# Cross-attention kernel: initial weight loads regrouped across queues, context-key replication issued as fewer broadcast DMAs, and the per-channel spread computed in a fused form

A Trainium2 kernel in raw Bass, reviewed for correctness before it was run.

## The reference

~~~python
import numpy as np
import jax
import jax.numpy as jnp
def _softmax(x, axis=-1):
    return jax.nn.softmax(x, axis=axis)
def _gelu(x):
    return jax.nn.gelu(x, approximate=True)
def _silu(x):
    return jax.nn.silu(x)
def _sigmoid(x):
    return jax.nn.sigmoid(x)
def _layernorm(x, axis=-1, eps=1e-05):
    m = jnp.mean(x, axis=axis, keepdims=True)
    v = jnp.var(x, axis=axis, keepdims=True)
    return (x - m) / jnp.sqrt(v + eps)
def _scatter_add(tgt, idx, src, axis=0):
    return tgt.at[idx].add(src)
def _segment_sum(src, seg, n):
    return jax.ops.segment_sum(src, seg, n)
kernel_name = 'mk_xattn_seq_d1_seqx_r8_237627'
def setup_inputs(seed: int=0):
    np.random.seed(seed)
    _w = jnp.asarray
    def _rec_inputs():
        import jax
        import jax.numpy as jnp
        _rk = jax.random.key(seed)
        x = -0.0002928 + 1 * jax.random.normal(jax.random.fold_in(_rk, 1), (64, 64, 256), jnp.float32)
        _lenS = 64 - jax.random.randint(jax.random.fold_in(_rk, 7), (64,), 0, max(1, 64 // 4) + 1, jnp.int32)
        _lenS2 = 64 - jax.random.randint(jax.random.fold_in(_rk, 8), (64,), 0, max(1, 64 // 4) + 1, jnp.int32)
        _ctx_2048P = jax.random.normal(jax.random.fold_in(_rk, 11), (64, 16, 256), jnp.float32)
        _ctx_2048c = jax.random.dirichlet(jax.random.fold_in(_rk, 511), 0.3 * jnp.ones((16,), jnp.float32), (64, 64))
        _ctx_2048t = jnp.einsum('bsk,bkd->bsd', _ctx_2048c, _ctx_2048P)
        _ctx_2048t = _ctx_2048t * jax.lax.rsqrt(jnp.mean(jnp.square(_ctx_2048t)) + 1e-12) * 0.953939
        ctx_2048 = -1.39393e-06 + 0.999914 * (_ctx_2048t + 0.3 * jax.random.normal(jax.random.fold_in(_rk, 611), (64, 64, 256), jnp.float32))
        return (x, ctx_2048)
    x, ctx_2048 = _rec_inputs()
    def _L0_xattn_setup():
        import jax, jax.numpy as jnp
        import numpy as np
        N, C, S, S2, H, CTX = (4, 64, 256, 256, 8, 64)
        EPS = 1e-05
        key = jax.random.key(seed)
        ks = jax.random.split(key, 6)
        sd = lambda fan: 1.0 / np.sqrt(fan)
        return {'input': jax.random.normal(ks[0], (N, C, S), jnp.float32), 'context': jax.random.normal(ks[1], (N, CTX, S2), jnp.float32), 'gamma': jnp.ones((C,), jnp.float32), 'beta': jnp.zeros((C,), jnp.float32), 'Wq': jax.random.normal(ks[2], (C * H, C), jnp.float32) * sd(C), 'bq': jnp.zeros((C * H,), jnp.float32), 'Wkv': jax.random.normal(ks[3], (C * H * 2, CTX), jnp.float32) * sd(CTX), 'bkv': jnp.zeros((C * H * 2,), jnp.float32), 'Wo': jax.random.normal(ks[4], (C, C * H), jnp.float32) * sd(C * H), 'bo': jnp.zeros((C,), jnp.float32)}
    _L0_xattn_all = _L0_xattn_setup()
    _L0_xattn_in = {k: v for k, v in _L0_xattn_all.items() if k in ('gamma', 'beta', 'Wq', 'bq', 'Wkv', 'bkv', 'Wo', 'bo')}
    del _L0_xattn_all
    return {'x': x, 'ctx_2048': ctx_2048, 'L0_xattn_gamma': _L0_xattn_in['gamma'], 'L0_xattn_beta': _L0_xattn_in['beta'], 'L0_xattn_Wq': _L0_xattn_in['Wq'], 'L0_xattn_bq': _L0_xattn_in['bq'], 'L0_xattn_Wkv': _L0_xattn_in['Wkv'], 'L0_xattn_bkv': _L0_xattn_in['bkv'], 'L0_xattn_Wo': _L0_xattn_in['Wo'], 'L0_xattn_bo': _L0_xattn_in['bo']}
def reference(x, ctx_2048, L0_xattn_gamma, L0_xattn_beta, L0_xattn_Wq, L0_xattn_bq, L0_xattn_Wkv, L0_xattn_bkv, L0_xattn_Wo, L0_xattn_bo):
    import jax
    import jax.numpy as jnp
    def _L0_xattn_ref(input, context, gamma, beta, Wq, bq, Wkv, bkv, Wo, bo):
        import jax, jax.numpy as jnp
        import numpy as np
        N, C, S, S2, H, CTX = (4, 64, 256, 256, 8, 64)
        EPS = 1e-05
        n, c, s = input.shape
        h = H
        mu = jnp.mean(input, axis=(1, 2), keepdims=True)
        var = jnp.var(input, axis=(1, 2), keepdims=True)
        xn = (input - mu) * jax.lax.rsqrt(var + EPS)
        xn = xn * gamma[None, :, None] + beta[None, :, None]
        q = jnp.einsum('oc,ncs->nos', Wq, xn) + bq[None, :, None]
        kv = jnp.einsum('od,nds->nos', Wkv, context) + bkv[None, :, None]
        q = q.reshape(n, h, c, s).transpose(0, 1, 3, 2)
        kv = kv.reshape(n, 2 * h, c, -1).transpose(0, 1, 3, 2)
        k, v = (kv[:, :h], kv[:, h:])
        scale = c ** (-0.25)
        att = jax.nn.softmax(jnp.einsum('nhqc,nhkc->nhqk', q * scale, k * scale), axis=-1)
        y = jnp.einsum('nhqk,nhkc->nhqc', att, v)
        y = y.transpose(0, 1, 3, 2).reshape(n, h * c, s)
        out = jnp.einsum('co,nos->ncs', Wo, y) + bo[None, :, None]
        return input + out
    x = _L0_xattn_ref(x, ctx_2048, L0_xattn_gamma, L0_xattn_beta, L0_xattn_Wq, L0_xattn_bq, L0_xattn_Wkv, L0_xattn_bkv, L0_xattn_Wo, L0_xattn_bo)
    return x
_drawn_inputs = setup_inputs
def setup_inputs(seed=0):
    import zlib
    import numpy as np
    out = dict(_drawn_inputs(seed))
    spreads = {'L0_xattn_gamma': (1.0, 0.2),
     'L0_xattn_beta': (0.0, 0.1),
     'L0_xattn_bq': (0.0, 0.1),
     'L0_xattn_bkv': (0.0, 0.1),
     'L0_xattn_bo': (0.0, 0.1)}
    factors = {}
    for name, (base, spread) in spreads.items():
        noise = np.random.default_rng([zlib.crc32(name.encode()), seed]).standard_normal(out[name].shape)
        drawn = base * np.exp(spread * noise) if base else spread * noise
        out[name] = jnp.asarray(drawn.astype(out[name].dtype))
    for name, factor in factors.items():
        out[name] = (out[name] * factor).astype(out[name].dtype)
    return out
~~~

## The kernel before

This version passed the check below.

~~~python
from contextlib import ExitStack
import concourse.bass as bass
from concourse import mybir
F32 = mybir.dt.float32
ALU = mybir.AluOpType
ACT = mybir.ActivationFunctionType
AX = mybir.AxisListType
B, C, S = 64, 64, 256
K, CK = 256, 64
H = 8
EPS = 1e-5
SCALE = float(C) ** -0.5
PS = 2
NPAIR = B // PS
UNITS = PS * H
STEPS = UNITS // 2
QT = S // 128
HP = H // 2
KB = K // 32
QB = 4
PAIRS_OF_BANKS = 2
SLOTS = 4
MIXES = 4
WARM_UP = 12
def at(kind, *times):
    return [(time, kind, i) for i, time in enumerate(times)]
PE_ORDER = (at('scores', 0.00, 1.12, 3.45, 4.98, 7.20, 10.10, 10.87, 13.52)
            + at('mix', 18.00, 18.76, 20.22, 21.75, 22.51, 23.96, 24.73, 25.42) + at('project_out', 30.21)
            + at('project_in', -4.44, -3.75) + at('mean', -16.22) + at('var', -15.24))
ACT_ORDER = (at('exp', 1.93, 3.39, 5.57, 7.31, 9.13, 12.04, 13.84, 15.63) + at('t', -2.59, -0.79, 1.00, 1.43)
             + at('z', 26.50, 27.24))
DVE_ORDER = (at('max', 0.98, 2.44, 4.61, 6.36, 8.18, 11.09, 11.92, 14.52)
             + at('recip', 4.28, 6.30, 8.04, 9.87, 10.78, 13.60, 15.35, 18.38)
             + at('turn', 7.19, 9.01, 9.93, 12.75, 13.66, 15.41, 19.42, 21.45) + at('moments', -30.11)
             + at('mean_var', -28.73) + at('spread', -15.74) + at('sample_var', -14.19)
             + at('turn_context', 4.34) + at('result', 32.64))
POOL_ORDER = (at('divide', 5.51, 6.92, 8.33, 10.63, 12.04, 13.80, 15.54, 18.58) + at('root', -12.01)
              + at('norm', -10.47, -6.26))
SYNC_ORDER = (at('load_x', -5.06) + at('load_c', 14.52) + at('load_ct', 5.14) + at('spread_context', 4.94)
              + at('residual', 24.64) + at('store', 33.14))
def in_order(order):
    return sorted(order, key=lambda work: work[0] % UNITS)
class Pair:
    def __init__(self, j, c):
        self.j, self.c = j, c
    def shift(self, n):
        return Pair(self.j, self.c + n)
    def exists(self):
        return not isinstance(self.j, int) or 0 <= self.c < NPAIR
    def first(self):
        return isinstance(self.j, int) and self.c == 0
    def parity(self):
        return self.c % 2
    def count(self, per_pair, k):
        return self.j * (2 * per_pair) + (per_pair * self.c + k)
    def dma_count(self, k):
        return self.j * 16 + 16 * (self.c // 2 + k)
    def rows(self):
        return self.j * (2 * PS) + PS * self.c
def work(pair, order):
    for at, kind, item in in_order(order):
        owner = pair.shift(-int(at // UNITS))
        if owner.exists():
            yield kind, item, owner
def wait(eng, sem, value):
    if not isinstance(value, int) or value > 0:
        eng.wait_ge(sem, value)
def on_both_halves(vector):
    return vector.unsqueeze(0).broadcast_to([2, C])
def walk(eng, steps):
    for c in range(-3, 3):
        steps(Pair(0, c))
    with eng.Fori(0, (NPAIR - 8) // 2) as j:
        steps(Pair(j, 3))
        steps(Pair(j, 4))
    for c in range(NPAIR - 5, NPAIR + 2):
        steps(Pair(0, c))
def build(nc, x, ctx, gamma, beta, Wq, bq, Wkv, bkv, Wo, bo, out):
    stack = ExitStack()
    with stack:
        def sb(name, shape, dt=F32):
            return stack.enter_context(nc.sbuf_tensor(name, shape, dt))
        def pb(name, shape):
            return stack.enter_context(nc.psum_tensor(name, shape, F32))
        def sem(name):
            return stack.enter_context(nc.semaphore(name))
        wq2 = sb("wq2", [128, HP, 2, C])
        wk = sb("wk", [128, HP, CK])
        wv2 = sb("wv2", [128, HP, 2, CK])
        wo = sb("wo", [C, H * C])
        bq_col = sb("bq_col", [128, HP])
        bv_col = sb("bv_col", [128, HP])
        bo2 = sb("bo2", [128, 1])
        gamma2 = sb("gamma2", [128, 1])
        beta_col = sb("beta_col", [C, 1])
        gamma_scaled = sb("gamma_scaled", [128, 1])
        qk = sb("qk", [128, H, CK])
        qk_gamma = sb("qk_gamma", [128, H, CK])
        d_part = sb("d_part", [128, HP])
        d_col = sb("d_col", [128, HP])
        wo_t2 = sb("wo_t2", [128, HP, 2, C])
        u = sb("u", [128, HP, C])
        out_bias = sb("out_bias", [128, 1])
        ident = sb("ident", [128, 128])
        ones = sb("ones", [128, 128])
        minus_half = sb("minus_half", [128, PS])
        x2 = [sb(f"x2_{i}", [128, PS, S]) for i in range(2)]
        c2 = [sb(f"c2_{i}", [128, PS, K]) for i in range(2)]
        x_res = [sb(f"x_res_{i}", [128, S]) for i in range(2)]
        ctx_rows = sb("ctx_rows", [128, PS, 2, K // QB])
        ctx_turned = sb("ctx_turned", [128, KB // QB, PS, C])
        ctx_keys = [sb(f"ctx_keys_{i}", [128, KB, PS, C]) for i in range(2)]
        moments = sb("moments", [128, PS, 6])
        mean_var = sb("mean_var", [128, PS, 2])
        mean = sb("mean", [128, PS])
        centred = sb("centred", [128, PS])
        squared = sb("squared", [128, PS])
        spread = sb("spread", [128, PS])
        variance = sb("variance", [128, PS])
        rstd = sb("rstd", [128, PS])
        xhat = sb("xhat", [128, PS, S])
        t = [sb(f"t_{i}", [128, HP, PS, S]) for i in range(2)]
        neg_max = sb("neg_max", [128, STEPS, 2 * QT])
        denom = sb("denom", [128, STEPS, 2 * QT])
        recip = sb("recip", [128, STEPS, 2 * QT])
        probs = sb("probs", [128, SLOTS, 2 * QT, K])
        probs_t = [sb(f"probs_t_{i}", [128, PS, KB, 2, HP, QT, 32]) for i in range(2)]
        z_sb = sb("z_sb", [128, PS, HP, S])
        y = [sb(f"y_{i}", [128, S]) for i in range(2)]
        fill = [pb(f"fill_{i}", [128, 2, 512]) for i in range(PAIRS_OF_BANKS)]
        z = pb("z", [128, QB, 512])
        qk_loaded = sem("qk_loaded")
        weights_loaded = sem("weights_loaded")
        x_loaded = [sem(f"x_loaded_{i}") for i in range(2)]
        c_loaded = [sem(f"c_loaded_{i}") for i in range(2)]
        ctx_rows_loaded = sem("ctx_rows_loaded")
        ctx_keys_loaded = [sem(f"ctx_keys_loaded_{i}") for i in range(2)]
        x_res_loaded = [sem(f"x_res_loaded_{i}") for i in range(2)]
        y_free = [sem(f"y_free_{i}") for i in range(2)]
        consts_ready = sem("consts_ready")
        w_mm = sem("w_mm")
        w_act = sem("w_act")
        w_dve = sem("w_dve")
        moments_ready = sem("moments_ready")
        mean_var_ready = sem("mean_var_ready")
        mean_summed = sem("mean_summed")
        centred_ready = sem("centred_ready")
        squared_ready = sem("squared_ready")
        spread_ready = sem("spread_ready")
        var_summed = sem("var_summed")
        variance_ready = sem("variance_ready")
        rstd_ready = sem("rstd_ready")
        xhat_ready = sem("xhat_ready")
        ctx_turned_ready = sem("ctx_turned_ready")
        projected = sem("projected")
        t_ready = sem("t_ready")
        scored = sem("scored")
        max_ready = sem("max_ready")
        exp_ready = sem("exp_ready")
        recip_ready = sem("recip_ready")
        probs_ready = sem("probs_ready")
        turned = sem("turned")
        mixed = sem("mixed")
        z_ready = sem("z_ready")
        summed_out = sem("summed_out")
        y_ready = sem("y_ready")
        qk_weights = [(gamma2[:, :], on_both_halves(gamma))] + [
            (wq2[:, :, i, :], Wq.rearrange("(p r) c -> r p c", r=128)) for i in range(2)]
        k_weights = [(wk[:, :, :], Wkv[0:H * C, :].rearrange("(p r) c -> r p c", r=128)),
                     (beta_col[:, :], beta.unsqueeze(1)), (bq_col[:, :], bq.rearrange("(p r) -> r p", r=128))]
        out_weights = [(wo[:, :], Wo), (bv_col[:, :], bkv[H * C:2 * H * C].rearrange("(p r) -> r p", r=128)),
                       (bo2[:, :], on_both_halves(bo))]
        v_weights = [(wv2[:, :, i, :], Wkv[H * C:2 * H * C, :].rearrange("(p r) c -> r p c", r=128)) for i in range(2)]
        QK_DMAS = len(qk_weights) + len(k_weights)
        OTHER_DMAS = len(out_weights) + len(v_weights)
        def load_weights(eng, weights, loaded):
            for dst, src in weights:
                eng.dma_start(dst, src, allow_slow_non_contiguous=True).then_inc(loaded, 16)
        block = stack.enter_context(nc.Block())
        @block.sync
        def _(sync):
            def load_x(pair, row):
                p = pair.parity()
                src = x[bass.ds(row, PS), :, :].rearrange("s c q -> c s q")
                for half in range(2):
                    sync.dma_start(x2[p][64 * half:64 * half + 64, :, :], src).then_inc(x_loaded[p], 16)
            def load_c(pair, row):
                p = pair.parity()
                src = ctx[bass.ds(row, PS), :, :].rearrange("s c q -> c s q")
                for half in range(2):
                    sync.dma_start(c2[p][64 * half:64 * half + 64, :, :], src).then_inc(c_loaded[p], 16)
            def load_ct(row):
                for g in range(QB):
                    src = ctx[bass.ds(row, PS), :, K // QB * g:K // QB * (g + 1)].rearrange("s (e j) k -> j s e k", j=32)
                    sync.dma_start(ctx_rows[32 * g:32 * g + 32, :, :, :], src).then_inc(ctx_rows_loaded, 16)
            load_x(Pair(0, 0), 0)
            for p in range(2):
                sync.sem_inc(y_free[p], 16)
            load_weights(sync, k_weights, qk_loaded)
            load_c(Pair(0, 0), 0)
            load_x(Pair(0, 1), 2)
            load_ct(0)
            load_weights(sync, v_weights, weights_loaded)
            load_c(Pair(0, 1), 2)
            AHEAD = {"load_x": 2, "load_c": 2, "load_ct": 1}
            def steps(pair):
                rows = {}
                for kind, item, owner in work(pair, SYNC_ORDER):
                    if kind != "spread_context":
                        row = owner.shift(AHEAD.get(kind, 0)).rows()
                        rows[kind] = row if isinstance(row, int) else sync.snap(row)
                for kind, item, owner in work(pair, SYNC_ORDER):
                    p = owner.parity()
                    if kind == "load_x" and owner.shift(2).exists():
                        wait(sync, xhat_ready, owner.count(PS, PS))
                        load_x(owner.shift(2), rows[kind])
                    elif kind == "load_c" and owner.shift(2).exists():
                        wait(sync, scored, owner.count(STEPS, STEPS))
                        load_c(owner.shift(2), rows[kind])
                    elif kind == "load_ct" and owner.shift(1).exists():
                        wait(sync, ctx_turned_ready, owner.count(1, 1))
                        load_ct(rows[kind])
                    elif kind == "spread_context":
                        wait(sync, ctx_turned_ready, owner.count(1, 1))
                        for g in range(QB):
                            for a in range(QB):
                                sync.dma_start(ctx_keys[p][32 * a:32 * a + 32, 2 * g:2 * g + 2, :, :],
                                               ctx_turned[32 * g:32 * g + 32, :, :, :]).then_inc(ctx_keys_loaded[p], 16)
                    elif kind == "residual":
                        if owner.shift(-2).exists():
                            wait(sync, y_ready, owner.shift(-2).count(1, 1))
                        sync.dma_start(x_res[p][:, :], x[bass.ds(rows[kind], PS), :, :].rearrange("s c q -> (s c) q")
                                       ).then_inc(x_res_loaded[p], 16)
                    elif kind == "store":
                        wait(sync, y_ready, owner.count(1, 1))
                        sync.dma_start(out[bass.ds(rows[kind], PS), :, :].rearrange("s c q -> (s c) q"),
                                       y[p][:, :]).then_inc(y_free[p], 16)
            walk(sync, steps)
            for p in range(2):
                sync.wait_ge(y_free[p], 16 * (NPAIR // 2 + 1))
        @block.tensor
        def _(pe):
            def warm_up():
                for _ in range(WARM_UP):
                    pe.matmul(fill[1][:, 1, 0:128], ones[:, :], ones[:, :], start=True, stop=True)
            def query_key_products():
                pe.wait_ge(qk_loaded, 16 * QK_DMAS)
                for h in range(H):
                    r = 64 * (h % 2)
                    mm = pe.matmul(fill[0][:, h % 2, CK * (h // 2):CK * (h // 2) + CK],
                                   wq2[r:r + 64, h // 2, :, :], wk[r:r + 64, h // 2, :], start=True, stop=True)
                mm.then_inc(w_mm, 1)
            def query_key_biases():
                pe.wait_ge(w_act, 3)
                for p in range(HP):
                    pe.matmul(fill[1][:, 0, p:p + 1], qk[0:64, 2 * p:2 * p + 2, :], beta_col[:, :], start=True, stop=True)
                for p in range(HP):
                    for r in (0, 64):
                        mm = pe.matmul(fill[1][r:r + 64, 0, HP + p:HP + p + 1], wk[r:r + 64, p, :],
                                       bq_col[r:r + 64, p:p + 1], start=True, stop=True)
                mm.then_inc(w_mm, 1)
            def turn_output_weights():
                pe.wait_ge(weights_loaded, 16 * OTHER_DMAS)
                pe.wait_ge(consts_ready, 4)
                pe.wait_ge(t_ready, HP)
                for p in range(HP):
                    mm = pe.transpose(z[:, 3, C * p:C * p + C], wo[:, 128 * p:128 * p + 128], ident[0:64, 0:64])
                mm.then_inc(w_mm, 1)
            def output_value_products():
                pe.wait_ge(w_act, 5)
                for h in range(H):
                    r = 64 * (h % 2)
                    mm = pe.matmul(z[:, 2 + h % 2, C * (h // 2):C * (h // 2) + C],
                                   wv2[r:r + 64, h // 2, :, :], wo_t2[r:r + 64, h // 2, 0, :], start=True, stop=True)
                mm.then_inc(w_mm, 1)
                for p in range(HP):
                    mm = pe.matmul(z[:, 0, 0:1], wo_t2[:, p, :, :], bv_col[:, p:p + 1],
                                   start=(p == 0), stop=(p == HP - 1))
                mm.then_inc(w_mm, 1)
            def scores(pair, k):
                s, hp, p = k // HP, k % HP, pair.parity()
                banks = fill[k % PAIRS_OF_BANKS]
                if k == 0:
                    wait(pe, c_loaded[p], pair.dma_count(1) * 2)
                if s == 0:
                    wait(pe, t_ready, pair.count(HP, hp + 1))
                if pair.first() and k == 1:
                    pe.wait_ge(w_dve, 3)
                owner, before = (pair, k - PAIRS_OF_BANKS) if k >= PAIRS_OF_BANKS else (pair.shift(-1), k - PAIRS_OF_BANKS + STEPS)
                if owner.exists():
                    wait(pe, exp_ready, owner.count(UNITS, 2 * before + 2))
                for qt in range(QT):
                    for o in range(2):
                        r = 64 * o
                        mm = pe.matmul(banks[:, o, K * qt:K * qt + K], t[p][r:r + 64, hp, s, 128 * qt:128 * qt + 128],
                                       c2[p][r:r + 64, s, :], start=True, stop=True)
                mm.then_inc(scored, 1)
            def project_in(pair, i):
                if i == 0:
                    wait(pe, xhat_ready, pair.count(PS, PS))
                if pair.shift(-2).exists():
                    wait(pe, z_ready, pair.shift(-2).count(2, i + 1))
                for o in range(2):
                    r = 64 * o
                    hp = 2 * i + o
                    mm = pe.matmul(z[:, hp, :], qk_gamma[r:r + 64, 2 * hp:2 * hp + 2, :], xhat[r:r + 64, :, :],
                                   start=True, stop=True)
                mm.then_inc(projected, 1)
            def mix(pair, i):
                s, p = i // MIXES, pair.parity()
                if i == 0:
                    wait(pe, turned, pair.count(STEPS, HP))
                    wait(pe, ctx_keys_loaded[p], pair.dma_count(1) * (4 * QB))
                    if pair.shift(-1).exists():
                        wait(pe, y_ready, pair.shift(-1).count(1, 1))
                    if pair.shift(1).exists():
                        wait(pe, t_ready, pair.shift(1).count(HP, HP))
                    if pair.shift(2).exists():
                        wait(pe, variance_ready, pair.shift(2).count(1, 1))
                elif i == MIXES:
                    wait(pe, turned, pair.count(STEPS, STEPS))
                for b in range(KB // MIXES * (i % MIXES), KB // MIXES * (i % MIXES + 1)):
                    for g in range(2):
                        for a in range(QB):
                            r = 32 * a
                            mm = pe.matmul(z[64 * g:64 * g + 64, a, S * s:S * s + S], ctx_keys[p][r:r + 32, b, s, :],
                                           probs_t[p][r:r + 32, s, b, g, :, :, :], start=(b == 0), stop=(b == KB - 1))
                if i % MIXES == MIXES - 1:
                    mm.then_inc(mixed, 1)
            def project_out(pair):
                wait(pe, z_ready, pair.count(2, 2))
                if pair.shift(2).exists():
                    wait(pe, t_ready, pair.shift(2).count(HP, 1))
                for hp in range(HP):
                    for s in range(PS):
                        mm = pe.matmul(z[64 * s:64 * s + 64, 0, 0:S], u[:, hp, :], z_sb[:, s, hp, :],
                                       start=(hp == 0), stop=(hp == HP - 1))
                mm.then_inc(summed_out, 1)
            def sum_means(pair):
                wait(pe, mean_var_ready, pair.count(PS, PS))
                if pair.shift(-1).exists():
                    wait(pe, t_ready, pair.shift(-1).count(HP, 2))
                if pair.shift(-1).exists():
                    wait(pe, variance_ready, pair.shift(-1).count(1, 1))
                pe.matmul(z[:, 1, 0:PS], ones[:, :], mean_var[:, :, 0], start=True, stop=True).then_inc(mean_summed, 1)
            def sum_spreads(pair):
                wait(pe, spread_ready, pair.count(1, 1))
                pe.matmul(z[:, 1, PS:2 * PS], ones[:, :], spread[:, :], start=True, stop=True).then_inc(var_summed, 1)
            def steps(pair):
                for kind, item, owner in work(pair, PE_ORDER):
                    if kind == "scores":
                        if owner.first() and item == 2:
                            turn_output_weights()
                        elif owner.first() and item == 4:
                            output_value_products()
                        scores(owner, item)
                    elif kind == "mix":
                        mix(owner, item)
                    elif kind == "project_out":
                        project_out(owner)
                    elif kind == "project_in":
                        if owner.first() and item == 0:
                            pe.wait_ge(w_dve, 1)
                        elif owner.shift(-1).first() and item == 0:
                            pe.wait_ge(w_act, 7)
                            pe.wait_ge(w_dve, 4)
                        project_in(owner, item)
                    elif kind == "mean":
                        sum_means(owner)
                        if owner.first():
                            query_key_products()
                    else:
                        sum_spreads(owner)
                        if owner.first():
                            query_key_biases()
            pe.wait_ge(consts_ready, 2)
            warm_up()
            walk(pe, steps)
        @block.scalar
        def _(act):
            def query_key_steps():
                act.wait_ge(qk_loaded, 16 * QK_DMAS)
                act.mul(gamma_scaled[:, :], gamma2[:, :], SCALE).then_inc(w_act, 1)
                act.wait_ge(w_mm, 1)
                for i in range(2):
                    act.copy(qk[:, i::2, :], fill[0][:, i, 0:HP * CK].rearrange("r (p c) -> r p c", p=HP)
                             ).then_inc(w_act, 1)
            def output_weight_steps():
                act.wait_ge(w_mm, 3)
                for i in range(2):
                    act.copy(wo_t2[:, :, i, :], z[:, 3, 0:HP * C].rearrange("r (p c) -> r p c", p=HP)
                             ).then_inc(w_act, 1)
            def output_value_steps():
                act.wait_ge(w_mm, 4)
                for i in range(2):
                    r = 64 * i
                    act.copy(u[r:r + 64, :, :], z[r:r + 64, 2 + i, 0:HP * C].rearrange("r (p c) -> r p c", p=HP)
                             ).then_inc(w_act, 1)
            def exponentials(pair, k):
                wait(act, max_ready, pair.count(STEPS, k + 1))
                owner, before = (pair, k - SLOTS) if k >= SLOTS else (pair.shift(-1), k - SLOTS + STEPS)
                if owner.exists():
                    wait(act, turned, owner.count(STEPS, before + 1))
                for o in range(2):
                    bank = fill[k % PAIRS_OF_BANKS][:, o, :]
                    for qt in range(QT):
                        g = QT * o + qt
                        ins = act.activation(probs[:, k % SLOTS, g, :], bank[:, K * qt:K * qt + K], ACT.Exp,
                                             bias=neg_max[:, k, g:g + 1], accum_out=denom[:, k, g:g + 1])
                    ins.then_inc(exp_ready, 1)
            def query_rows(pair, hp):
                if hp % 2 == 0:
                    wait(act, projected, pair.count(HP // 2, hp // 2 + 1))
                if pair.shift(-2).exists():
                    wait(act, scored, pair.shift(-2).count(STEPS, HP + hp + 1))
                act.activation(t[pair.parity()][:, hp, :, :], z[:, hp, :], ACT.Identity,
                               bias=d_col[:, hp:hp + 1]).then_inc(t_ready, 1)
            def copy_z(pair, i):
                wait(act, mixed, pair.count(PS, PS))
                if i == 0 and pair.shift(-1).exists():
                    wait(act, summed_out, pair.shift(-1).count(1, 1))
                act.copy(z_sb[:, :, :, :].rearrange("p s h (t a j) -> p a (s h t) j", t=QT, a=QB)[:, 2 * i:2 * i + 2, :, :],
                         z[:, 2 * i:2 * i + 2, :].rearrange("p a (g j) -> p a g j", j=32)).then_inc(z_ready, 1)
            def steps(pair):
                for kind, item, owner in work(pair, ACT_ORDER):
                    if kind == "t":
                        if owner.first() and item == 0:
                            act.wait_ge(w_dve, 3)
                        query_rows(owner, item)
                    elif kind == "exp":
                        if owner.first() and item == 2:
                            output_weight_steps()
                        elif owner.first() and item == 4:
                            output_value_steps()
                        exponentials(owner, item)
                    else:
                        copy_z(owner, item)
            load_weights(act, qk_weights, qk_loaded)
            load_weights(act, out_weights, weights_loaded)
            query_key_steps()
            walk(act, steps)
        @block.vector
        def _(dve):
            def query_key_steps():
                dve.wait_ge(w_act, 3)
                dve.tensor_scalar(qk_gamma[:, :, :], qk[:, :, :], gamma_scaled[:, 0:1], None, ALU.mult
                                  ).then_inc(w_dve, 1)
            def query_key_bias_steps():
                dve.wait_ge(w_mm, 2)
                dve.tensor_scalar(d_part[:, :], fill[1][:, 0, 0:HP], SCALE, None, ALU.mult).then_inc(w_dve, 1)
                dve.wait_ge(w_dve, 2)
                dve.scalar_tensor_tensor(out=d_col[:, :], in0=fill[1][:, 0, HP:2 * HP], scalar=SCALE, in1=d_part[:, :],
                                         op0=ALU.mult, op1=ALU.add).then_inc(w_dve, 1)
            def first_normalise():
                dve.wait_ge(rstd_ready, 1)
                for s in range(PS):
                    dve.tensor_scalar(xhat[:, s, :], x2[0][:, s, :], mean[:, s:s + 1], rstd[:, s:s + 1],
                                      ALU.subtract, ALU.mult).then_inc(xhat_ready, 1)
            def output_value_steps():
                dve.wait_ge(w_mm, 5)
                dve.tensor_tensor(out_bias[:, :], z[:, 0, 0:1], bo2[:, :], ALU.add).then_inc(w_dve, 1)
            def row_max(pair, k):
                wait(dve, scored, pair.count(STEPS, k + 1))
                dve.tensor_reduce(neg_max[:, k, :],
                                  fill[k % PAIRS_OF_BANKS][:, :, :].rearrange("p o (t k) -> p (o t) k", t=QT),
                                  AX.X, ALU.max, negate=True).then_inc(max_ready, 1)
            def reciprocal(pair, k):
                wait(dve, exp_ready, pair.count(UNITS, 2 * k + 2))
                dve.reciprocal(recip[:, k, :], denom[:, k, :]).then_inc(recip_ready, 1)
            def turn(pair, k):
                wait(dve, probs_ready, pair.count(STEPS, k + 1))
                s, hp, p = k // HP, k % HP, pair.parity()
                if hp == 0 and pair.shift(-2).exists():
                    wait(dve, mixed, pair.shift(-2).count(PS, s + 1))
                dve.transpose(probs_t[p][:, s, :, :, hp, :, :].rearrange("p b o t j -> p o t b j"),
                              probs[:, k % SLOTS, :, :].rearrange("p (o t) (b j) -> p o t b j", t=QT, j=32)
                              ).then_inc(turned, 1)
            def turn_context(pair):
                wait(dve, ctx_rows_loaded, pair.count(16 * QB, 16 * QB))
                if pair.shift(-1).exists():
                    before = pair.shift(-1)
                    wait(dve, ctx_keys_loaded[before.parity()], before.dma_count(1) * (4 * QB))
                dve.transpose(ctx_turned[:, :, :, :].rearrange("p b s (e j) -> p (s e) b j", j=32),
                              ctx_rows[:, :, :, :].rearrange("p s e (b i) -> p (s e) b i", i=32)).then_inc(ctx_turned_ready, 1)
            def channel_moments(pair):
                p = pair.parity()
                wait(dve, x_loaded[p], pair.dma_count(1) * 2)
                for s in range(PS):
                    dve.bn_stats(moments[:, s, :], x2[p][:, s, :]).then_inc(moments_ready, 1)
            def channel_mean_var(pair):
                for s in range(PS):
                    dve.bn_aggr(mean_var[:, s, :], moments[:, s, :]).then_inc(mean_var_ready, 1)
            def channel_spread(pair):
                wait(dve, mean_summed, pair.count(1, 1))
                if pair.shift(-1).exists():
                    wait(dve, xhat_ready, pair.shift(-1).count(PS, PS))
                dve.tensor_copy(mean[:, :], z[:, 1, 0:PS]).then_inc(centred_ready, 1)
                dve.tensor_tensor(centred[:, :], mean_var[:, :, 0], z[:, 1, 0:PS], ALU.subtract
                                  ).then_inc(centred_ready, 1)
                wait(dve, centred_ready, pair.count(2, 2))
                dve.tensor_tensor(squared[:, :], centred[:, :], centred[:, :], ALU.mult).then_inc(squared_ready, 1)
                wait(dve, squared_ready, pair.count(1, 1))
                dve.tensor_tensor(spread[:, :], squared[:, :], mean_var[:, :, 1], ALU.add).then_inc(spread_ready, 1)
            def sample_variance(pair):
                wait(dve, var_summed, pair.count(1, 1))
                dve.tensor_scalar(variance[:, :], z[:, 1, PS:2 * PS], EPS, None, ALU.add).then_inc(variance_ready, 1)
            def result(pair):
                p = pair.parity()
                wait(dve, summed_out, pair.count(1, 1))
                wait(dve, x_res_loaded[p], pair.dma_count(1))
                wait(dve, y_free[p], pair.dma_count(1))
                dve.scalar_tensor_tensor(out=y[p][:, :], in0=z[:, 0, 0:S], scalar=out_bias[:, 0:1], in1=x_res[p][:, :],
                                         op0=ALU.add, op1=ALU.add).then_inc(y_ready, 1)
            def steps(pair):
                for kind, item, owner in work(pair, DVE_ORDER):
                    if kind == "max":
                        row_max(owner, item)
                        if owner.first() and item == 4:
                            output_value_steps()
                    elif kind == "recip":
                        reciprocal(owner, item)
                    elif kind == "turn":
                        turn(owner, item)
                    elif kind == "moments":
                        channel_moments(owner)
                        wait(dve, moments_ready, owner.count(PS, PS))
                    elif kind == "mean_var":
                        channel_mean_var(owner)
                    elif kind == "spread":
                        channel_spread(owner)
                    elif kind == "sample_var":
                        sample_variance(owner)
                        if owner.first():
                            query_key_steps()
                            first_normalise()
                            query_key_bias_steps()
                    elif kind == "turn_context":
                        turn_context(owner)
                    elif kind == "result":
                        result(owner)
            walk(dve, steps)
        @block.gpsimd
        def _(pool):
            pool.memset(ident[:, :], 0.0).then_inc(consts_ready, 1)
            pool.memset(ones[:, :], 1.0 / 128).then_inc(consts_ready, 1)
            pool.memset(minus_half[:, :], -0.5).then_inc(consts_ready, 1)
            pool.wait_ge(consts_ready, 3)
            pool.affine_select(out=ident[:, :], in_=ident[:, :], compare_op=ALU.not_equal, fill=1.0, base=0,
                               pattern=[[-1, 128]], channel_multiplier=1).then_inc(consts_ready, 1)
            def divide(pair, k):
                wait(pool, recip_ready, pair.count(STEPS, k + 1))
                p = probs[:, k % SLOTS, :, :]
                pool.tensor_tensor(p, p, recip[:, k, :].unsqueeze(2).broadcast_to([128, 2 * QT, K]), ALU.mult
                                   ).then_inc(probs_ready, 1)
            def inverse_root(pair):
                wait(pool, variance_ready, pair.count(1, 1))
                wait(pool, x_loaded[pair.parity()], pair.dma_count(1) * 2)
                if pair.shift(-1).exists():
                    wait(pool, xhat_ready, pair.shift(-1).count(PS, PS))
                    wait(pool, projected, pair.shift(-1).count(HP // 2, HP // 2))
                pool.tensor_tensor(rstd[:, :], variance[:, :], minus_half[:, :], ALU.pow).then_inc(rstd_ready, 1)
            def normalise(pair, s):
                p = pair.parity()
                pool.tensor_scalar(xhat[:, s, :], x2[p][:, s, :], mean[:, s:s + 1], rstd[:, s:s + 1],
                                   ALU.subtract, ALU.mult).then_inc(xhat_ready, 1)
            def steps(pair):
                for kind, item, owner in work(pair, POOL_ORDER):
                    if kind == "divide":
                        divide(owner, item)
                    elif kind == "root":
                        inverse_root(owner)
                        wait(pool, rstd_ready, owner.count(1, 1))
                    else:
                        if not owner.first():
                            normalise(owner, item)
            walk(pool, steps)
_INS = ["x", "ctx_2048", "L0_xattn_gamma", "L0_xattn_beta", "L0_xattn_Wq", "L0_xattn_bq", "L0_xattn_Wkv",
        "L0_xattn_bkv", "L0_xattn_Wo", "L0_xattn_bo"]
def kernel(**inputs):
    import numpy as np
    import concourse.bacc as bacc
    from concourse.bass_utils import run_bass_kernel_spmd
    nc = bacc.Bacc("TRN2", target_bir_lowering=False, num_devices=1)
    arrays, args = {}, []
    for name in _INS:
        a = np.ascontiguousarray(inputs[name])
        arrays[f"in_{name}"] = a
        args.append(nc.dram_tensor(f"in_{name}", a.shape, mybir.dt.from_np(a.dtype), kind="ExternalInput").ap())
    args.append(nc.dram_tensor("out", (B, C, S), F32, kind="ExternalOutput").ap())
    build(nc, *args)
    r = run_bass_kernel_spmd(nc, [arrays], core_ids=[0])
    return r.results[0]["out"]
~~~

## The change

The change trims fixed overheads. The large key weight `wk` moves to the ScalarE queue with `Wq`, and the three small vectors go to the sync queue. The sixteen SBUF-to-SBUF copies that replicate each turned context quarter onto four partition groups become four DMAs, each with a broadcast source. The squared deviation plus variance becomes one `tensor_scalar` per sample with two per-partition scalars, which removes a buffer, a semaphore and a wait.

~~~diff
--- before.py
+++ after.py
@@ -113,9 +113,8 @@
         moments = sb("moments", [128, PS, 6])
         mean_var = sb("mean_var", [128, PS, 2])
         mean = sb("mean", [128, PS])
         centred = sb("centred", [128, PS])
-        squared = sb("squared", [128, PS])
         spread = sb("spread", [128, PS])
         variance = sb("variance", [128, PS])
         rstd = sb("rstd", [128, PS])
         xhat = sb("xhat", [128, PS, S])
@@ -144,9 +143,8 @@
         moments_ready = sem("moments_ready")
         mean_var_ready = sem("mean_var_ready")
         mean_summed = sem("mean_summed")
         centred_ready = sem("centred_ready")
-        squared_ready = sem("squared_ready")
         spread_ready = sem("spread_ready")
         var_summed = sem("var_summed")
         variance_ready = sem("variance_ready")
         rstd_ready = sem("rstd_ready")
@@ -163,16 +161,16 @@
         mixed = sem("mixed")
         z_ready = sem("z_ready")
         summed_out = sem("summed_out")
         y_ready = sem("y_ready")
-        qk_weights = [(gamma2[:, :], on_both_halves(gamma))] + [
+        qk_weights = [(wk[:, :, :], Wkv[0:H * C, :].rearrange("(p r) c -> r p c", r=128))] + [
             (wq2[:, :, i, :], Wq.rearrange("(p r) c -> r p c", r=128)) for i in range(2)]
-        k_weights = [(wk[:, :, :], Wkv[0:H * C, :].rearrange("(p r) c -> r p c", r=128)),
-                     (beta_col[:, :], beta.unsqueeze(1)), (bq_col[:, :], bq.rearrange("(p r) -> r p", r=128))]
+        qk_vectors = [(gamma2[:, :], on_both_halves(gamma)), (beta_col[:, :], beta.unsqueeze(1)),
+                      (bq_col[:, :], bq.rearrange("(p r) -> r p", r=128))]
         out_weights = [(wo[:, :], Wo), (bv_col[:, :], bkv[H * C:2 * H * C].rearrange("(p r) -> r p", r=128)),
                        (bo2[:, :], on_both_halves(bo))]
         v_weights = [(wv2[:, :, i, :], Wkv[H * C:2 * H * C, :].rearrange("(p r) c -> r p c", r=128)) for i in range(2)]
-        QK_DMAS = len(qk_weights) + len(k_weights)
+        QK_DMAS = len(qk_weights) + len(qk_vectors)
         OTHER_DMAS = len(out_weights) + len(v_weights)
         def load_weights(eng, weights, loaded):
             for dst, src in weights:
                 eng.dma_start(dst, src, allow_slow_non_contiguous=True).then_inc(loaded, 16)
@@ -195,9 +193,9 @@
                     sync.dma_start(ctx_rows[32 * g:32 * g + 32, :, :, :], src).then_inc(ctx_rows_loaded, 16)
             load_x(Pair(0, 0), 0)
             for p in range(2):
                 sync.sem_inc(y_free[p], 16)
-            load_weights(sync, k_weights, qk_loaded)
+            load_weights(sync, qk_vectors, qk_loaded)
             load_c(Pair(0, 0), 0)
             load_x(Pair(0, 1), 2)
             load_ct(0)
             load_weights(sync, v_weights, weights_loaded)
@@ -222,11 +220,12 @@
                         load_ct(rows[kind])
                     elif kind == "spread_context":
                         wait(sync, ctx_turned_ready, owner.count(1, 1))
                         for g in range(QB):
-                            for a in range(QB):
-                                sync.dma_start(ctx_keys[p][32 * a:32 * a + 32, 2 * g:2 * g + 2, :, :],
-                                               ctx_turned[32 * g:32 * g + 32, :, :, :]).then_inc(ctx_keys_loaded[p], 16)
+                            keys = ctx_keys[p][:, 2 * g:2 * g + 2, :, :].rearrange("(a j) b s c -> a j b s c", a=QB)
+                            turned_keys = ctx_turned[32 * g:32 * g + 32, :, :, :]
+                            sync.dma_start(keys, turned_keys.unsqueeze(0).broadcast_to([QB, 32, KB // QB, PS, C])
+                                           ).then_inc(ctx_keys_loaded[p], 16)
                     elif kind == "residual":
                         if owner.shift(-2).exists():
                             wait(sync, y_ready, owner.shift(-2).count(1, 1))
                         sync.dma_start(x_res[p][:, :], x[bass.ds(rows[kind], PS), :, :].rearrange("s c q -> (s c) q")
@@ -309,9 +308,9 @@
             def mix(pair, i):
                 s, p = i // MIXES, pair.parity()
                 if i == 0:
                     wait(pe, turned, pair.count(STEPS, HP))
-                    wait(pe, ctx_keys_loaded[p], pair.dma_count(1) * (4 * QB))
+                    wait(pe, ctx_keys_loaded[p], pair.dma_count(1) * QB)
                     if pair.shift(-1).exists():
                         wait(pe, y_ready, pair.shift(-1).count(1, 1))
                     if pair.shift(1).exists():
                         wait(pe, t_ready, pair.shift(1).count(HP, HP))
@@ -343,9 +342,9 @@
                 if pair.shift(-1).exists():
                     wait(pe, variance_ready, pair.shift(-1).count(1, 1))
                 pe.matmul(z[:, 1, 0:PS], ones[:, :], mean_var[:, :, 0], start=True, stop=True).then_inc(mean_summed, 1)
             def sum_spreads(pair):
-                wait(pe, spread_ready, pair.count(1, 1))
+                wait(pe, spread_ready, pair.count(PS, PS))
                 pe.matmul(z[:, 1, PS:2 * PS], ones[:, :], spread[:, :], start=True, stop=True).then_inc(var_summed, 1)
             def steps(pair):
                 for kind, item, owner in work(pair, PE_ORDER):
                     if kind == "scores":
@@ -478,9 +477,9 @@
             def turn_context(pair):
                 wait(dve, ctx_rows_loaded, pair.count(16 * QB, 16 * QB))
                 if pair.shift(-1).exists():
                     before = pair.shift(-1)
-                    wait(dve, ctx_keys_loaded[before.parity()], before.dma_count(1) * (4 * QB))
+                    wait(dve, ctx_keys_loaded[before.parity()], before.dma_count(1) * QB)
                 dve.transpose(ctx_turned[:, :, :, :].rearrange("p b s (e j) -> p (s e) b j", j=32),
                               ctx_rows[:, :, :, :].rearrange("p s e (b i) -> p (s e) b i", i=32)).then_inc(ctx_turned_ready, 1)
             def channel_moments(pair):
                 p = pair.parity()
@@ -497,11 +496,11 @@
                 dve.tensor_copy(mean[:, :], z[:, 1, 0:PS]).then_inc(centred_ready, 1)
                 dve.tensor_tensor(centred[:, :], mean_var[:, :, 0], z[:, 1, 0:PS], ALU.subtract
                                   ).then_inc(centred_ready, 1)
                 wait(dve, centred_ready, pair.count(2, 2))
-                dve.tensor_tensor(squared[:, :], centred[:, :], centred[:, :], ALU.mult).then_inc(squared_ready, 1)
-                wait(dve, squared_ready, pair.count(1, 1))
-                dve.tensor_tensor(spread[:, :], squared[:, :], mean_var[:, :, 1], ALU.add).then_inc(spread_ready, 1)
+                for s in range(PS):
+                    dve.tensor_scalar(spread[:, s:s + 1], centred[:, s:s + 1], centred[:, s:s + 1], mean_var[:, s, 1:2],
+                                      ALU.mult, ALU.add).then_inc(spread_ready, 1)
             def sample_variance(pair):
                 wait(dve, var_summed, pair.count(1, 1))
                 dve.tensor_scalar(variance[:, :], z[:, 1, PS:2 * PS], EPS, None, ALU.add).then_inc(variance_ready, 1)
             def result(pair):
~~~

## The check

The check is the build for the chip, then a run in the instruction-level simulator with its race detector on. The run must end, and the outputs must be finite and agree with the reference within bounds. The ways it can end:

A. it passes
B. a data race: two accesses to the same memory (SBUF, PSUM or DRAM) that nothing orders, a PSUM bank conflict among them
C. a semaphore race: a wait that different increments can meet, or an increment or clear that is not ordered with a wait and can change what the wait sees
D. deadlock or hang: instructions wait on each other for ever, whether the build finds the cycle, the simulator stops, or the run times out
E. NaN or inf turns up in an output or on the way
F. wrong values: finite, but they differ from the reference by more than the check allows
G. a read of memory that was never written or still holds another tile's data, or an access out of bounds
H. the build refuses the kernel: no space, an operand or instruction that the hardware rules do not allow, or a check of the builder such as low-precision accumulation
I. the chip stops the program with an error

## The review, before the run

**Context-key replication (highest risk).** Each DMA now writes `ctx_keys[p][:, 2 * g:2 * g + 2, :, :].rearrange("(a j) b s c -> a j b s c", a=QB)`. It reads `turned_keys.unsqueeze(0).broadcast_to([QB, 32, KB // QB, PS, C])`.

Read as flat tensor indices, the mapping is right. Destination partition 32a+j receives source partition 32g+j, which is what the sixteen copies did. `b s c` is contiguous on both sides (256 elements), so the pattern reduces to three dims of 4, 32 and 256. No destination element is named twice, and a source may repeat.

The doubt is the form of the operands. On both sides `j`, a non-leading dim, steps whole partitions, and the source's leading dim has step 0. The Trainium skill (DMA: Bandwidth & Descriptors) says the partition is taken from dim 0 only and that such a pattern builds but mis-addresses on the chip.

Read that way, the source would stay on partition 32g and walk 32 KiB, out of `ctx_turned`'s 1 KiB row. The destination would touch only partitions 0, 32, 64 and 96 and walk past its 4 KiB row. If the builder enforces the rule, this is a refusal. If the simulator follows it, the result is stray accesses, races or NaN. If the simulator indexes flat, the values are correct. No line of the kernel settles which; this place deserves the least trust.

**`ctx_keys_loaded` counts.** There are four DMAs of 16 per pair, so 64. Both waits use `dma_count(1) * QB`, which is 64·(c//2+1), and inside the loop `j` adds 64 per trip for each parity. These match in `mix` and `turn_context`.

**Reuse of `ctx_keys[p]`.** `result(c)` comes at 0.64 of step c+2 on VectorE. It waits for `summed_out`, which follows `mixed(c)`. `turn_context(c+2)` comes at 4.34 of the same step, and the DMA waits for its `ctx_turned_ready`. So the write follows the last read.

**Reuse of `ctx_turned`.** The next transpose waits for the previous pair's full key count, so its source reads are done.

**Weight loads.** `qk_weights` has 3 entries and `qk_vectors` has 3, so `QK_DMAS` is still 6. The PE and ScalarE waits demand all 96, so order across the two queues does not matter. `gamma2`, `beta_col`, `bq_col` and `wk` are all read after that wait or after `w_act`.

**Spread.** `tensor_scalar` computes centred·centred + variance. Both pointer scalars are fp32 `[128, 1]`, which meets the same-dtype rule in the Trainium skill (VectorE: DVE Perf Modes). `centred` is guarded by `wait(dve, centred_ready, pair.count(2, 2))`. `mean_var` is ordered through `mean_var_ready`, the PE matmul and `mean_summed`.

**`spread_ready` counts.** There are two increments per pair, and `sum_spreads` waits for `pair.count(PS, PS)`, which is 2c+2. It has no other waiter. No use of `squared` or `squared_ready` remains.

**Reuse of `spread`, `centred` and `mean_var`.** `sample_variance(c+1)` waits for `var_summed` at 1.81 of step c, after both spread instructions and the matmul have finished. `bn_aggr` for pair c+2 comes at 3.27. The next `spread` and `centred` writes come a step later. Removing the `squared_ready` wait opens no hazard, because the new pair of instructions writes disjoint columns and neither reads the other's result.

**Trips.** Prologue pairs, 12 loop trips of two pairs and the epilogue are unchanged. Both expressions are linear in `j`.

**PSUM and numerics.** No bank's owner changes, and the arithmetic is the same in fp32.

Everything but the DMA form closes. The counts and mapping favour a pass under flat indexing, but that confidence is limited.

A 0.44, B 0.07, C 0.02, D 0.02, E 0.05, F 0.08, G 0.11, H 0.20, I 0.01.

Forecast: A

## The result

The version was refused by the build.

~~~text
AssertionError: Cannot rearrange SBTensorHandle or PSumTensorHandle across different partitions
  line 178, in build: @block.sync
  line 237, in _: walk(sync, steps)
  line 72, in walk: steps(Pair(0, c))
  line 224, in steps: keys = ctx_keys[p][:, 2 * g:2 * g + 2, :, :].rearrange("(a j) b s c -> a j b s c", a=QB)
~~~

## The repair

A later version passed the same check. Against the failing version:

~~~diff
--- before.py
+++ after.py
@@ -49,6 +49,8 @@
         return not isinstance(self.j, int) or 0 <= self.c < NPAIR
     def first(self):
         return isinstance(self.j, int) and self.c == 0
+    def early(self):
+        return isinstance(self.j, int) and self.c < 2
     def parity(self):
         return self.c % 2
     def count(self, per_pair, k):
@@ -221,10 +223,9 @@
                     elif kind == "spread_context":
                         wait(sync, ctx_turned_ready, owner.count(1, 1))
                         for g in range(QB):
-                            keys = ctx_keys[p][:, 2 * g:2 * g + 2, :, :].rearrange("(a j) b s c -> a j b s c", a=QB)
-                            turned_keys = ctx_turned[32 * g:32 * g + 32, :, :, :]
-                            sync.dma_start(keys, turned_keys.unsqueeze(0).broadcast_to([QB, 32, KB // QB, PS, C])
-                                           ).then_inc(ctx_keys_loaded[p], 16)
+                            for a in range(QB):
+                                sync.dma_start(ctx_keys[p][32 * a:32 * a + 32, 2 * g:2 * g + 2, :, :],
+                                               ctx_turned[32 * g:32 * g + 32, :, :, :]).then_inc(ctx_keys_loaded[p], 16)
                     elif kind == "residual":
                         if owner.shift(-2).exists():
                             wait(sync, y_ready, owner.shift(-2).count(1, 1))
@@ -272,6 +273,7 @@
                     mm = pe.matmul(z[:, 2 + h % 2, C * (h // 2):C * (h // 2) + C],
                                    wv2[r:r + 64, h // 2, :, :], wo_t2[r:r + 64, h // 2, 0, :], start=True, stop=True)
                 mm.then_inc(w_mm, 1)
+            def output_biases():
                 for p in range(HP):
                     mm = pe.matmul(z[:, 0, 0:1], wo_t2[:, p, :, :], bv_col[:, p:p + 1],
                                    start=(p == 0), stop=(p == HP - 1))
@@ -309,7 +311,7 @@
                 s, p = i // MIXES, pair.parity()
                 if i == 0:
                     wait(pe, turned, pair.count(STEPS, HP))
-                    wait(pe, ctx_keys_loaded[p], pair.dma_count(1) * QB)
+                    wait(pe, ctx_keys_loaded[p], pair.dma_count(1) * (4 * QB))
                     if pair.shift(-1).exists():
                         wait(pe, y_ready, pair.shift(-1).count(1, 1))
                     if pair.shift(1).exists():
@@ -352,6 +354,8 @@
                             turn_output_weights()
                         elif owner.first() and item == 4:
                             output_value_products()
+                        elif owner.first() and item == 5:
+                            output_biases()
                         scores(owner, item)
                     elif kind == "mix":
                         mix(owner, item)
@@ -450,10 +454,12 @@
                 dve.wait_ge(w_dve, 2)
                 dve.scalar_tensor_tensor(out=d_col[:, :], in0=fill[1][:, 0, HP:2 * HP], scalar=SCALE, in1=d_part[:, :],
                                          op0=ALU.mult, op1=ALU.add).then_inc(w_dve, 1)
-            def first_normalise():
-                dve.wait_ge(rstd_ready, 1)
+            def early_normalise(c):
+                dve.wait_ge(rstd_ready, c + 1)
+                if c > 0:
+                    dve.wait_ge(projected, c * (HP // 2))
                 for s in range(PS):
-                    dve.tensor_scalar(xhat[:, s, :], x2[0][:, s, :], mean[:, s:s + 1], rstd[:, s:s + 1],
+                    dve.tensor_scalar(xhat[:, s, :], x2[c][:, s, :], mean[:, s:s + 1], rstd[:, s:s + 1],
                                       ALU.subtract, ALU.mult).then_inc(xhat_ready, 1)
             def output_value_steps():
                 dve.wait_ge(w_mm, 5)
@@ -478,7 +484,7 @@
                 wait(dve, ctx_rows_loaded, pair.count(16 * QB, 16 * QB))
                 if pair.shift(-1).exists():
                     before = pair.shift(-1)
-                    wait(dve, ctx_keys_loaded[before.parity()], before.dma_count(1) * QB)
+                    wait(dve, ctx_keys_loaded[before.parity()], before.dma_count(1) * (4 * QB))
                 dve.transpose(ctx_turned[:, :, :, :].rearrange("p b s (e j) -> p (s e) b j", j=32),
                               ctx_rows[:, :, :, :].rearrange("p s e (b i) -> p (s e) b i", i=32)).then_inc(ctx_turned_ready, 1)
             def channel_moments(pair):
@@ -514,10 +520,12 @@
                 for kind, item, owner in work(pair, DVE_ORDER):
                     if kind == "max":
                         row_max(owner, item)
-                        if owner.first() and item == 4:
+                        if owner.first() and item == 5:
                             output_value_steps()
                     elif kind == "recip":
                         reciprocal(owner, item)
+                        if owner.first() and item == 0:
+                            early_normalise(1)
                     elif kind == "turn":
                         turn(owner, item)
                     elif kind == "moments":
@@ -531,7 +539,7 @@
                         sample_variance(owner)
                         if owner.first():
                             query_key_steps()
-                            first_normalise()
+                            early_normalise(0)
                             query_key_bias_steps()
                     elif kind == "turn_context":
                         turn_context(owner)
@@ -570,7 +578,7 @@
                         inverse_root(owner)
                         wait(pool, rstd_ready, owner.count(1, 1))
                     else:
-                        if not owner.first():
+                        if not owner.early():
                             normalise(owner, item)
             walk(pool, steps)
 _INS = ["x", "ctx_2048", "L0_xattn_gamma", "L0_xattn_beta", "L0_xattn_Wq", "L0_xattn_bq", "L0_xattn_Wkv",
~~~

## Which parts matter

Each of these was run through the same check:

- only the part of the repair at lines 52 to 52 (from `def parity(self):`) of the failing version: was refused by the build, as before
- only the part of the repair at lines 224 to 275 (from `keys = ctx_keys[p][:, 2 * g:2 * g + 2, :, :].rearrange("(a j) b s c ->`) of the failing version: deadlocked ("DeadlockException: Deadlock detected! / simulate(): machine quiescent with 22 timeline(s) still parked — deadlock: /   core 0 I-100: parked on SemWait { wait: SyncWait { sync_type: semaphore, id: 129, ant_name: Some("scored"), wait_mode: sem_ge_imm, wait_value: Some(8), wait_reg: None }, receive_overhead_ns: 0 }")
- the repair without its part at lines 312 to 355 (from `wait(pe, ctx_keys_loaded[p], pair.dma_count(1) * QB)`) of the failing version: deadlocked ("DeadlockException: Deadlock detected! / simulate(): machine quiescent with 17 timeline(s) still parked — deadlock: /   core 0 I-100: parked on SemWait { wait: SyncWait { sync_type: semaphore, id: 129, ant_name: Some("scored"), wait_mode: sem_ge_imm, wait_value: Some(8), wait_reg: None }, receive_overhead_ns: 0 }")
- the repair without its part at lines 517 to 521 (from `if owner.first() and item == 4:`) of the failing version: deadlocked ("DeadlockException: Deadlock detected! / simulate(): machine quiescent with 43 timeline(s) still parked — deadlock: /   core 0 I-2700: parked on SemWait { wait: SyncWait { sync_type: semaphore, id: 127, ant_name: Some("projected"), wait_mode: sem_ge_imm, wait_value: Some(3), wait_reg: None }, receive_overhead_ns: 8 }")

## Why

The fault is one expression in the `spread_context` branch: `ctx_keys[p][:, 2 * g:2 * g + 2, :, :].rearrange("(a j) b s c -> a j b s c", a=QB)`. `ctx_keys[p]` is an SBUF tensor, and its leading dim is the 128 partitions. The pattern splits that dim into `a` (4 groups) and `j` (32 partitions). The builder does not allow this: "Cannot rearrange SBTensorHandle or PSumTensorHandle across different partitions".

The refusal comes while the sync block is traced. `walk` starts with `for c in range(-3, 3)`. `spread_context` sits at 4.94, so its owner is the step's own pair, which first exists at c = 0. The first rearrange there, with g = 0, raises the assertion. The kernel was never built or simulated, so no semaphore count or transfer played a part.

The broadcast source on the next lines, `turned_keys.unsqueeze(0).broadcast_to([QB, 32, KB // QB, PS, C])`, was not reached. Whether the builder would take it is not settled.

The repair brings back `for a in range(QB):` with `ctx_keys[p][32 * a:32 * a + 32, 2 * g:2 * g + 2, :, :]` as destination. Each copy then takes its partitions from a plain slice of dim 0. This removes the illegal construct; it does not merely silence a check.

There are again 16 DMAs of 16 per pair, 256 in all. The waits in `mix` and `turn_context` must therefore return from `dma_count(1) * QB` (64 per use of a parity) to `dma_count(1) * (4 * QB)`. With 64 they would pass after a quarter of the increments.

The rest of the repair is a separate rescheduling: `early`, `early_normalise` and `output_biases`. The partial runs bear this out.

- With only the part at 52, which is the `early` method, the build refused as before.
- With only the part at 224 to 275, the refusal went and a deadlock came. That part also puts the bias matmuls under `def output_biases():`, and nothing there calls it, so `w_mm` stops at 4. In code order VectorE runs `row_max` for item 4 of pair 0, then waits at `dve.wait_ge(w_mm, 5)`, so `w_dve` never reaches 4. PE issues `scores` 0 to 6 of pair 0 and then waits at `pe.wait_ge(w_dve, 4)` before `project_in` of pair 1, ahead of `scores` 7. `scored` stays at 7, and the message shows a wait for 8.
- Without the part at 312 to 355, the call of `output_biases()` is missing, and the same wait on `scored` for 8 appears.
- Without the part at 517 to 521, nobody normalises pair 1: GpSimd skips it through `early()`, and `early_normalise(1)` is not called. PE waits for `xhat_ready` 4 before `project_in` of pair 1, and ScalarE's `query_rows` for pair 1 waits for `projected` 3, as the message says.

These deadlocks come from halves of the rescheduling and say nothing about the refused line.

By reading, the restored copy loop plus the two `(4 * QB)` waits, with nothing else, should be a sufficient repair; that version was not run. The regrouped weight loads and the fused `spread` remain in the version that passed, so they did no harm in that run.

## On a chip

The assertion stops the program before it can reach a chip. The pattern would do harm if it got there: the Trainium skill (DMA: Bandwidth & Descriptors) says the DGE takes the partition from dim 0 only and applies later partition steps inside that partition's row, measured on trn2, so most of the keys would land in unrelated SBUF bytes.

## The review in hindsight

The review found the place and the cause. It said that `j` is a non-leading dim stepping whole partitions, called this the least trusted spot, and wrote "If the builder enforces the rule, this is a refusal". It chose A at 0.44 and gave H 0.20.

The step that went wrong is resting the forecast on "The counts and mapping favour a pass under flat indexing", which is true only under its own condition. Matching counts and a correct flat mapping say nothing about whether the operand is legal. A pass needed both a builder that accepts the view and a simulator that indexes it flat. Neither was shown. The rule cited in the review says that such a pattern builds, and its account of the chip spoke against the second.

"No line of the kernel settles which" is true as far as proof goes, but the code leaned one way. Every other `rearrange` on an SBUF or PSUM tensor keeps its first name (`p` or `r`) alone in front. Leading dims are split or merged only on DRAM tensors. Apart from the small vectors that `on_both_halves` broadcasts on the DRAM side, replication across partitions by DMA was written as slices, as in `for half in range(2)` and the old `32 * a:32 * a + 32`.

The closures on weight loads, the `spread_ready` counts and the fused spread agree with the later passing run. The `ctx_keys_loaded` count of 64 per pair was never run, because the later version went back to 256.

## What to carry to other kernels

When a change merges several SBUF DMAs into one, check first that each SBUF operand takes its partitions from dim 0 alone. A `rearrange` that split the leading dim of an SBUF tensor was refused by the builder here, however right its flat mapping was, and the message names PSUM tensors as well. Reach several partition groups with separate sliced DMAs, and change every wait on their semaphore together with the number of DMAs.
